# A change to a kernel

A Trainium2 kernel in raw Bass. Each change is traced through the code before it is run; then its result is given, and at the end why.

## The inputs

From the reference program:

~~~python
kernel_name = 'mk_seq_preln_d1_jaxref_r4_7b5705'
_drawn_inputs = setup_inputs
def setup_inputs(seed: int=0):
    np.random.seed(seed)
    _w = jnp.asarray
    def _L0_attn_setup():
        import jax, jax.numpy as jnp
        import numpy as np
        D_MODEL = 512
        N_HEADS = 32
        N_KV_HEADS = 8
        D_K = D_MODEL // N_HEADS
        REPS = N_HEADS // N_KV_HEADS
        B, S = (2, 512)
        key = jax.random.key(seed)
        ks = jax.random.split(key, 6)
        sd = 1.0 / np.sqrt(D_MODEL)
        return {'x': jax.random.normal(ks[0], (B, S, D_MODEL), jnp.float32), 'Wq': jax.random.normal(ks[1], (D_MODEL, N_HEADS * D_K), jnp.float32) * sd, 'bq': jnp.zeros((N_HEADS * D_K,), jnp.float32), 'Wk': jax.random.normal(ks[2], (D_MODEL, N_KV_HEADS * D_K), jnp.float32) * sd, 'bk': jnp.zeros((N_KV_HEADS * D_K,), jnp.float32), 'Wv': jax.random.normal(ks[3], (D_MODEL, N_KV_HEADS * D_K), jnp.float32) * sd, 'bv': jnp.zeros((N_KV_HEADS * D_K,), jnp.float32), 'Wo': jax.random.normal(ks[4], (N_HEADS * D_K, D_MODEL), jnp.float32) * sd, 'bo': jnp.zeros((D_MODEL,), jnp.float32)}
    _L0_attn_in = _L0_attn_setup()
    def _L0_ffn_setup():
        import jax, jax.numpy as jnp
        import numpy as np
        NUM_EXPERTS_PER_TOK = 2
        key = jax.random.key(seed)
        k1, k2, k3, k4 = jax.random.split(key, 4)
        B, S, D, O, E = (4, 512, 512, 512, 8)
        x = jax.random.normal(k1, (B, S, D), dtype=jnp.float32)
        gate_w = jax.random.normal(k2, (E, D), dtype=jnp.float32) * (1.0 / np.sqrt(D))
        expert_w = jax.random.normal(k3, (E, O, D), dtype=jnp.float32) * (1.0 / np.sqrt(D))
        expert_b = jax.random.normal(k4, (E, O), dtype=jnp.float32) * 0.01
        return {'x': x, 'gate_w': gate_w, 'expert_w': expert_w, 'expert_b': expert_b}
    _L0_ffn_in = _L0_ffn_setup()
    _d = {'L0_attn_x': _L0_attn_in['x'], 'L0_attn_Wq': _L0_attn_in['Wq'], 'L0_attn_bq': _L0_attn_in['bq'], 'L0_attn_Wk': _L0_attn_in['Wk'], 'L0_attn_bk': _L0_attn_in['bk'], 'L0_attn_Wv': _L0_attn_in['Wv'], 'L0_attn_bv': _L0_attn_in['bv'], 'L0_attn_Wo': _L0_attn_in['Wo'], 'L0_attn_bo': _L0_attn_in['bo'], 'L0_ffn_gate_w': _L0_ffn_in['gate_w'], 'L0_ffn_expert_w': _L0_ffn_in['expert_w'], 'L0_ffn_expert_b': _L0_ffn_in['expert_b']}
    _x0 = _d['L0_attn_x']
    _d['L0_attn_x'] = jax.random.normal(jax.random.fold_in(jax.random.key(seed), 1), (1, 2048, 512), dtype=_x0.dtype)
    del _x0
    return _d
def setup_inputs(seed=0):
    import zlib
    import numpy as np
    out = dict(_drawn_inputs(seed))
    spreads = {'L0_attn_bq': (0.0, 0.312),
     'L0_attn_bk': (0.0, 0.8),
     'L0_attn_bv': (0.0, 0.1),
     'L0_attn_bo': (0.0, 0.1)}
    factors = {'L0_ffn_expert_b': 8.0}
    for name, (base, spread) in spreads.items():
        noise = np.random.default_rng([zlib.crc32(name.encode()), seed]).standard_normal(out[name].shape)
        drawn = base * np.exp(spread * noise) if base else spread * noise
        out[name] = jnp.asarray(drawn.astype(out[name].dtype))
    for name, factor in factors.items():
        out[name] = (out[name] * factor).astype(out[name].dtype)
    return out
~~~

## The kernel

This version passes the check below. Parts that the changes do not touch are left out, as marked.

~~~python
from contextlib import ExitStack
import concourse.bass as bass
from concourse import mybir
ALU = mybir.AluOpType
ACT = mybir.ActivationFunctionType
AX = mybir.AxisListType
F32 = mybir.dt.float32
BF16 = mybir.dt.bfloat16
U32 = mybir.dt.uint32
F32R = mybir.dt.float32r
P = 128
EPS = 1e-5
def preln_attention_moe(nc, x, Wq, bq, Wk, bk, Wv, bv, Wo, bo, gate_w, expert_w, expert_b, out):
    _, T, D = x.shape
    E = gate_w.shape[1]
    KVD = Wk.shape[1]
    DK = 16
    G = KVD // DK
    REP = D // KVD
    KD = D // P
    CH = 512
    NC = T // CH
    TT = CH // P
    NKT = T // P
    NKC = T // CH
    N = G * NC
    SCALE = DK ** -0.5
    CROW = 3 * DK
    ROWS = CROW + 2
    HALVES = (0, 64)
    NQD = NKD = 3 * len(HALVES)
    PROJ = [(0, 0)] + [(0, u) for u in range(1, 5)] + [(c, 0) for c in range(1, NC)]
    EARLY = len(PROJ)
    PROJ += [(c, u) for c in range(1, NC) for u in range(1, 5)]
    PROJ_BANK = [u if p < EARLY else [0, 1, 6, 7][u - 1] for p, (c, u) in enumerate(PROJ)]
    SLOTS = 4
    KSLOTS = 4
    SPLIT, MAX_T = 9, 10
    PRING = 16
    UNITS = NKT * REP
    SBANKS = [0, 1, 7]
    RING = [("score", u) for u in range(UNITS)]
    RING.insert(REP * 3, ("outputs", 0))
    RING.insert(REP * (MAX_T + 1) + 1, ("maxima", 0))
    assert len(RING) % len(SBANKS) == 0
    MUNITS = REP * TT * NKC // 2
    AHEAD = MUNITS - 2 * SPLIT
    def maximum_of(i, kt):
        return (i + 1, AHEAD + 2 * kt) if kt < SPLIT else (i + 2, 2 * (kt - SPLIT))
    NS = 2 * T // P + E - 1
    SR = 4
    slots_x = nc.dram_tensor("slots_x", [NS * P, D], F32).ap()
    slots_y = nc.dram_tensor("slots_y", [NS * P, D], F32).ap()
    q_parts = nc.dram_tensor("q_parts", [2, D, T], F32).ap()
    k_parts = nc.dram_tensor("k_parts", [2, KVD, T], F32).ap()
    heads_out = nc.dram_tensor("heads_out", [NC, P, TT, G + 1, REP * DK], F32).ap()
    x_t = x.rearrange("a (n p) d -> p (a n) d", p=P)
    out_t = out.rearrange("a (n p) d -> p (a n) d", p=P)
    with ExitStack() as ctx:
        def sb(name, shape, dt=F32):
            return ctx.enter_context(nc.sbuf_tensor(name, shape, dt))
        def sem(name):
            return ctx.enter_context(nc.semaphore(name))
        bank = ctx.enter_context(nc.psum_tensor("bank", [P, 8, CH], F32))
        v_cur = sb("v_cur", [P, NKT, 2 * DK])
        wg_sb = sb("wg_sb", [P, KD, E])
        be_sb = sb("be_sb", [P, D])
        ident = sb("ident", [P, P])
        bq_sb = sb("bq_sb", [P, KD])
        bk_sb = sb("bk_sb", [P, 1])
        bo_sb = sb("bo_sb", [P, D])
        ones = sb("ones", [P, P])
        before = sb("before", [P, P])
        before_tile = sb("before_tile", [P, NKT + 1, E])
        upto = sb("upto", [P, E, E])
        rev = sb("rev", [P, NKT, E])
        steps128 = sb("steps128", [P, E, NKT])
        slot_no = sb("slot_no", [1, NS, E])
        stats = sb("stats", [P, TT, 6])
        mv = sb("mv", [P, TT, 2])
        std = sb("std", [P, TT])
        rstd = sb("rstd", [P, TT])
        mv2 = sb("mv2", [P, NKT, 2])
        std2 = sb("std2", [P, NKT])
        rstd2 = sb("rstd2", [P, NKT])
        eps_sb = sb("eps_sb", [P, 1])
        table_warm = sb("table_warm", [P, 2])
        max_kc = sb("max_kc", [P, MUNITS])
        max_q = sb("max_q", [P, REP * TT])
        shift = sb("shift", [REP * TT, 2, P], F32R)
        o_acc = sb("o_acc", [P, CH])
        o_rec = sb("o_rec", [P, TT, REP, 1])
        o_norm = sb("o_norm", [P, TT, REP, DK])
        gates = sb("gates", [P, NKT, E])
        g_w = sb("g_w", [P, 2, NKT, 1])
        slot_i = sb("slot_i", [P, 2, NKT], U32)
        expert_i = sb("expert_i", [1, NS], U32)
        g_pad = sb("g_pad", [P, 2, P])
        g_padT = sb("g_padT", [P, 2, P])
        def in_turn(*turns):
            made = []
            for turn in turns:
                with ExitStack() as stack:
                    made.append([stack.enter_context(nc.sbuf_tensor(name, shape, dt)) for name, shape, dt in turn])
            return made
        (xT, parts, qf), = in_turn(
            [("xT", [P, NC, KD, CH], F32), ("parts", [P, 5, 2, CH], F32R), ("qf", [P, 5, CH], F32)])
        with nc.sbuf_tensor("we_raw", [P, E, KD, D], F32) as we_raw:
            pass
        we_lo = sb("we_lo", [P, E, KD, D], F32R)
        ((wo_raw, wo_hi), (wo_lo,), (xn2, logits, logits2, pick, first, second, chosen, top, g_exp, totals, counts,
                                     tiles_of, grid, grid8, slot_f, expert_cmp, expert_f)) = in_turn(
            [("wo_raw", [P, KD, D], F32), ("wo_hi", [P, KD, D], F32R)],
            [("wo_lo", [P, KD, D], F32R)],
            [("xn2", [P, SR, D], F32),
             ("logits", [P, NKT, E], F32),
             ("logits2", [P, NKT, E], F32),
             ("pick", [P, NKT, E], F32),
             ("first", [P, NKT, E], F32),
             ("second", [P, NKT, E], F32),
             ("chosen", [P, NKT + 1, E], F32),
             ("top", [P, 4, NKT, 1], F32),
             ("g_exp", [P, 3, NKT, 1], F32),
             ("totals", [P, P], F32),
             ("counts", [P, E], F32),
# ... lines 126 to 140 left out
        EA = 4
# ... lines 142 to 249 left out
        def ring_bank(entry):
            return SBANKS[RING.index(entry) % len(SBANKS)]
        B_OUT, B_MAX = ring_bank(("outputs", 0)), ring_bank(("maxima", 0))
        block = ctx.enter_context(nc.Block())
# ... lines 254 to 283 left out
            def place_values(g):
                pool.tensor_copy(v_cur[:, :, 0:DK], v_all[:, :, bass.ds(g * DK, DK)]).then_inc(v_ready, 1)
# ... lines 286 to 303 left out
            def load_expert(e):
                pool.dma_start(we_raw[:, bass.ds(e, 1), :, :].squeeze(1),
                               expert_w[bass.ds(e, 1)].squeeze(0).rearrange("(k p) n -> p k n", p=P)).then_inc(wc_dma, 16)
# ... lines 307 to 336 left out
        def _(sp):
# ... lines 338 to 348 left out
            def wait_first(s, value):
                sp.wait_ge(s, value)
                sp.sem_inc(sp_passed, 1)
            def store_parts(p):
                c, u = PROJ[p]
                sp.wait_ge(parts_ready, p + 1)
                dst = k_parts if u == 0 else q_parts[:, (u - 1) * P:u * P, :]
                sp.dma_start(dst[:, :, c * CH:(c + 1) * CH].rearrange("a p s -> p a s"),
                             parts[:, u, :, :].bitcast(F32)).then_inc(parts_stored, 16)
            def load_keys(g, done):
                src = [k_parts[a].rearrange("(g d) s -> g d s", d=DK)[g] for a in range(2)]
                for r in HALVES:
                    for row, a in ((0, 0), (DK, 0), (2 * DK, 1)):
                        sp.dma_start(k_st[r + row:r + row + DK, g % KSLOTS, :].bitcast(F32), src[a]).then_inc(done, 16)
            def load_queries(j):
                g, qc, slot = j // NC, j % NC, j % SLOTS
                src = [q_parts[a].rearrange("(f d) s -> d f s", d=DK)[:, g * REP:(g + 1) * REP, qc * CH:(qc + 1) * CH]
                       for a in range(2)]
                for r in HALVES:
                    for row, a in ((0, 0), (DK, 1), (2 * DK, 0)):
                        sp.dma_start(q_st[r + row:r + row + DK, slot, :, :].bitcast(F32), src[a]).then_inc(q_dma, 16)
                sp.wait_ge(q_dma, 16 * NQD * (j + 1))
            def place_shift(j):
                sp.wait_ge(neg_ready, 1 + j + 1)
                for r in HALVES:
                    for a in range(2):
                        dst = q_st[r + CROW + a:r + CROW + a + 1, j % SLOTS, :, :].bitcast(F32)
                        sp.dma_start(dst.rearrange("o h (t q) -> o (h t) q", t=TT),
                                     shift[:, a, :].bitcast(F32)).then_inc(shift_dma, 16)
                sp.wait_ge(shift_dma, 1 + 64 * (j + 1))
            def store_heads(i):
                wait_first(onorm_ready, 1 + i + 1)
                slot = i + NC - 1
                dst = heads_out[bass.ds(slot % NC, 1)].squeeze(0)
                sp.dma_start(dst[:, :, bass.ds(slot // NC, 1), :].squeeze(2),
                             o_norm[:, :, :, :].rearrange("p t h d -> p t (h d)")).then_inc(o_dma, 16)
# ... lines 385 to 398 left out
            for i in range(N - 2):
                store_heads(i)
                place_shift(i + 1)
                if i + SLOTS < N:
                    sp.wait_ge(s_full, UNITS * (i + 1))
                    if i % NC == NC - 1 and i // NC + KSLOTS < G:
                        load_keys(i // NC + KSLOTS, kr_dma)
                        sp.wait_ge(kr_dma, 16 * NKD * (i // NC + KSLOTS))
                    load_queries(i + SLOTS)
            def load_heads(c):
                src = heads_out[bass.ds(c, 1)].squeeze(0)
                sp.dma_start(at[:, bass.ds((c + 1) % 2, 1), :, :].squeeze(1),
                             src[:, :, 1:G + 1, :].rearrange("p t g f -> p t (g f)")).then_inc(at_dma, 16)
# ... lines 412 to 423 left out
            with sp.Fori(2, NC) as c:
                wait_first(at_full, TT * (c - 1))
                wait_first(at_dma, 16 * c)
                load_heads(c)
            def load_slots(s, b):
                sp.dma_start(xs[:, b, :], slots_x[bass.ds(s * P, P), :]).then_inc(xs_dma[b], 16)
            def store_slots(s, b):
                wait_first(y_evac, SR + s + 1)
                sp.dma_start(slots_y[bass.ds(s * P, P), :], ys[:, b, :]).then_inc(ys_dma[b], 16)
            for b in range(SR):
                sp.wait_ge(sc_dma[b], 32 * (NKT // SR))
            for b in range(SR):
                load_slots(b, b)
            with sp.Fori(0, (NS - SR) // SR) as m:
                for b in range(SR):
                    wait_first(xt_full, m * SR + b + 1)
                    load_slots((m + 1) * SR + b, b)
                    store_slots(m * SR + b, b)
            for s in range((NS - SR) // SR * SR, NS):
                if s + SR < NS:
                    sp.wait_ge(xt_full, s + 1)
                    load_slots(s + SR, s % SR)
                store_slots(s, s % SR)
            with sp.Fori(0, NKT) as n:
                wait_first(sum2, SR + n + 1)
                sp.dma_start(out_t[:, bass.ds(n, 1), :], x2_all[:, bass.ds(n, 1), :]).then_inc(out_dma, 16)
            sp.wait_ge(out_dma, 16 * NKT)
        @block.scalar
        def _(act):
            for s, n in ((t_evac, 2), (p_ready, 3)):
                act.sem_inc(s, n)
            act.wait_ge(x_ready, 2)
            act.dma_start(wk_sb[:, :, :], Wk.rearrange("(k p) n -> p k n", p=P)).then_inc(wa_dma, 16)
            act.dma_start(wq_sb[:, :, :], Wq.rearrange("(k p) n -> p k n", p=P)).then_inc(wa_dma, 16)
            act.dma_start(wv_sb[:, :, :], Wv.rearrange("(k p) n -> p k n", p=P)).then_inc(wa_dma, 16)
            act.dma_start(bq_sb[:, :], bq).then_inc(wa_dma, 16)
            act.dma_start(bk_sb[:, :], bk).then_inc(wa_dma, 16)
            for t in range(TT):
                act.dma_start(bv_sb[:, t, :], bv.partition_broadcast(P)).then_inc(wa_dma, 16)
            act.wait_ge(consts, 1)
            def deviation(c):
                act.wait_ge(mv_ready, c + 1)
                act.activation(std[:, :], mv[:, :, 1], ACT.Sqrt, bias=eps_sb[:, 0:1]).then_inc(std_ready, 1)
            def evacuate_transposes(c):
                for t in range(TT):
                    act.wait_ge(t_full, c * TT + t + 1)
                    act.activation(xT[:, c, :, t * P:(t + 1) * P],
                                   bank[:, 6 + t % 2, :].rearrange("p (k s) -> p k s", k=KD),
                                   ACT.Copy).then_inc(t_evac, 1)
            def evacuate_projection(p):
                u = PROJ[p][1]
                act.wait_ge(proj_full, p + 1)
                bias = bk_sb[:, 0:1] if u == 0 else bq_sb[:, u - 1:u]
                act.activation(qf[:, u, :], bank[:, PROJ_BANK[p], :], ACT.Identity, bias=bias).then_inc(proj_evac, 1)
                act.wait_ge(proj_evac, p + 1)
                act.activation(parts[:, u, 0, :], qf[:, u, :], ACT.Copy).then_inc(hi_ready, 1)
            act.activation(table_warm[:, 0:1], eps_sb[:, :], ACT.Sqrt)
            deviation(0)
            evacuate_transposes(0)
            act.wait_ge(wa_dma, 16 * 9)
            deviation(1)
            for p in range(5):
                evacuate_projection(p)
            for c in range(1, NC):
                evacuate_transposes(c)
                if c < NC - 1:
                    deviation(c + 1)
                act.wait_ge(parts_stored, 16 * (4 + c))
                evacuate_projection(4 + c)
            for p in range(EARLY, len(PROJ)):
                if PROJ[p][1] == 1:
                    act.wait_ge(parts_stored, 16 * p)
                evacuate_projection(p)
                if p == EARLY + 3:
                    act.wait_ge(wo_dma, 16)
                    act.activation(wo_hi[:, :, :], wo_raw[:, :, :], ACT.Copy).then_inc(wo_split, 1)
                    act.activation(table_warm[:, 1:2], eps_sb[:, :], ACT.Exp)
            def copy_outputs(i):
                act.wait_ge(pv_done, PRING // REP + NKT * i)
                act.activation(o_acc[:, :], bank[:, 6, :], ACT.Copy).then_inc(o_ready, 1)
            with act.Fori(0, N) as i:
                for u in range(UNITS):
                    if u == 3:
                        copy_outputs(i)
                    act.wait_ge(s_full, UNITS * i + u + 1)
                    if u % REP == 0:
                        act.wait_ge(pv_done, NKT * i + u // REP + 1)
                    act.activation(probs[:, u % PRING, :], bank[:, ring_bank(("score", u)), :],
                                   ACT.Exp, scale=SCALE).then_inc(p_ready, 1)
            copy_outputs(N)
            def hi(dst, src):
                return act.activation(dst, src, ACT.Copy)
            def expert_hi(e):
                hi(we_hi[:, bass.ds(e, 1), :, :].squeeze(1), we_raw[:, bass.ds(e, 1), :, :].squeeze(1)).then_inc(we_split, 1)
            def attention_hi(n, t):
                act.wait_ge(at_full, n + 1)
                hi(atT_hi[:, t % 2, :, :], bank[:, 2 + t % 2, :].rearrange("p (k s) -> p k s", k=KD)).then_inc(at_hi, 1)
            def gate_evac(g, t):
                act.wait_ge(gt_full, g + 1)
                act.activation(xgT[:, t % 2, :, :], bank[:, t % 2, :].rearrange("p (k s) -> p k s", k=KD),
                               ACT.Copy).then_inc(gt_evac, 1)
            def logits_evac(k):
                act.wait_ge(lg_full, k + 1)
                act.activation(lgT[:, :], bank[0:E, 6, :], ACT.Copy).then_inc(lgT_ready, 1)
            def chunk(c, with_gate, last):
                for t in range(TT):
                    if not (last and t == TT - 1):
                        attention_hi(TT * c + t + 1, t + 1)
                    if with_gate:
                        gate_evac(TT * (c - 1) + t, t)
                        if t == 0 and not (isinstance(c, int) and c == 1):
                            logits_evac(c - 2)
                    if t == 1:
                        expert_hi(c)
                act.wait_ge(mv2_ready, c + 1)
                act.activation(std2[:, bass.ds(TT * c, TT)], mv2[:, bass.ds(TT * c, TT), 1],
                               ACT.Sqrt, bias=eps_sb[:, 0:1]).then_inc(std2_ready, 1)
            act.wait_ge(wc_dma, 16 * (3 + E))
            act.wait_ge(pv_done, PRING // REP + NKT * N)
            attention_hi(0, 0)
            chunk(0, False, False)
            chunk(1, True, False)
            with act.Fori(2, NC - 1) as c:
                chunk(c, True, False)
            chunk(NC - 1, True, True)
            for t in range(TT):
                gate_evac(TT * (NC - 1) + t, t)
                if t == 0:
                    logits_evac(NC - 2)
            logits_evac(NC - 1)
            act.wait_ge(gl_full, 1)
            def transposed_hi(q, b):
                act.wait_ge(xt_full, q + 1)
                hi(x2T_hi[:, b, :, :], bank[:, 5 + b, :].rearrange("p (k s) -> p k s", k=KD)).then_inc(xt_hi, 1)
            def output_evac(s, b):
                act.wait_ge(y_full, s + 1)
                act.wait_ge(ys_dma[b], 16 * (s // SR) + 16)
                act.activation(ys[:, b, :], bank[:, b, :], ACT.Copy).then_inc(y_evac, 1)
            act.wait_ge(gd_ready, 1)
            act.activation(g_exp[:, 1, :, :], g_exp[:, 0, :, :], ACT.Exp).then_inc(ge_ready, 1)
            for e in range(EA, E):
                expert_hi(e)
            with act.Fori(0, NKT // 2) as m:
                for b in range(2):
                    act.wait_ge(gT_full, 2 * m + b + 1)
                    act.activation(g_padT[:, b, :], bank[:, 7, b * P:(b + 1) * P], ACT.Copy).then_inc(gT_evac, 1)
            def slot_step(s, b):
                if not (isinstance(s, int) and s == NS - 1):
                    transposed_hi(s + 1, (b + 1) % 2)
                output_evac(s, b)
            transposed_hi(0, 0)
            with act.Fori(0, NS // SR) as m:
                for b in range(SR):
                    slot_step(m * SR + b, b)
            for s in range(NS // SR * SR, NS):
                slot_step(s, s % SR)
        @block.tensor
        def _(pe):
            pe.wait_ge(ident_ready, 1)
            pe.wait_ge(consts, 4)
            def transpose_chunk(c):
                for t in range(TT):
                    pe.wait_ge(xn_ready, c * TT + t + 1)
                    pe.wait_ge(t_evac, c * TT + t + 1)
                    for k in range(KD):
                        mm = pe.transpose(bank[:, 6 + t % 2, k * P:(k + 1) * P], xn[:, t, k * P:(k + 1) * P], ident[:, :])
                    mm.then_inc(t_full, 1)
            def projection_step(p, k):
                c, u = PROJ[p]
                before_p = [q for q in range(p) if PROJ_BANK[q] == PROJ_BANK[p]]
                if k == 0 and before_p:
                    pe.wait_ge(proj_evac, before_p[-1] + 1)
                w = wk_sb[:, k, :] if u == 0 else wq_sb[:, k, (u - 1) * P:u * P]
                mm = pe.matmul(bank[:, PROJ_BANK[p], :], w, xT[:, c, k, :], start=(k == 0), stop=(k == KD - 1))
                if k == KD - 1:
                    mm.then_inc(proj_full, 1)
# ... lines 600 to 617 left out
            def max_half(j, m, q):
                h, qt, half = m // (2 * TT), m // 2 % TT, m % 2
                if q == 0:
                    pe.wait_ge(m_done, MUNITS * j + m + 1)
                r = HALVES[q]
                return pe.matmul(bank[:, 2 + 2 * (m % 2) + q, :], q_st[r:r + CROW, j % SLOTS, h, qt * P:(qt + 1) * P],
                                 k_st[r:r + CROW, j // NC % KSLOTS, (2 * half + q) * CH:(2 * half + q + 1) * CH],
                                 start=True, stop=True)
            def max_unit(j, m):
                max_half(j, m, 0)
                max_half(j, m, 1).then_inc(m_full, 1)
            def max_transpose(j):
                pe.wait_ge(maxq_ready, j + 1)
                pe.transpose(bank[0:REP * TT, B_MAX, 0:P], max_q[:, :], ident[:, :]).then_inc(mT_full, 1)
            def ring_bank_free(i, entry):
                r = RING.index(entry) - len(SBANKS)
                kind, u = RING[r]
                if r < 0:
                    pe.wait_ge(p_ready, UNITS * i + u - UNITS + len(SBANKS) + 1)
                elif kind == "score":
                    pe.wait_ge(p_ready, len(SBANKS) + UNITS * i + u + 1)
                elif kind == "outputs":
                    pe.wait_ge(onorm_ready, 2 + i)
                else:
                    pe.wait_ge(neg_ready, min(i, N - 2) + 3)
            def score_unit(i, u):
                kt, h = u // REP, u % REP
                ring_bank_free(i, ("score", u))
                r = HALVES[h % 2]
                pe.matmul(bank[:, ring_bank(("score", u)), :], k_st[r:r + ROWS, i // NC % KSLOTS, kt * P:(kt + 1) * P],
                          q_st[r:r + ROWS, i % SLOTS, h, :], start=True, stop=True).then_inc(s_full, 1)
            def value_product(i, kt, part):
                if part == 0:
                    pe.wait_ge(p_ready, len(SBANKS) + UNITS * i + REP * (kt + 1))
                half = slice(part * CH // 2, (part + 1) * CH // 2)
                for h in range(REP):
                    mm = pe.matmul(bank[32 * h:32 * h + 32, 6, half], v_cur[:, kt, :],
                                   probs[:, (REP * kt + h) % PRING, half],
                                   start=(kt == 0 and part == 0), stop=(kt == NKT - 1 and part == 1),
                                   skip_group_check=True)
                if part == 1:
                    mm.then_inc(pv_done, 1)
            def output_transpose(i):
                pe.wait_ge(o_ready, i + 1)
                if i == N:
                    pe.wait_ge(p_ready, len(SBANKS) + UNITS * N)
                else:
                    ring_bank_free(i, ("outputs", 0))
                for t in range(TT):
                    mm = pe.transpose(bank[:, B_OUT, t * P:(t + 1) * P], o_acc[:, t * P:(t + 1) * P], ident[:, :])
                mm.then_inc(oT_full, 1)
            steps = [(p, k) for p in range(EARLY, len(PROJ)) for k in range(KD)]
            ALONE = 14
            for p, k in steps[:ALONE]:
                projection_step(p, k)
            pe.wait_ge(proj_evac, EARLY)
            pe.wait_ge(v_evac, NC)
            pe.wait_ge(k0_dma, 16 * NKD)
            pe.wait_ge(ones_ready, 16 * KSLOTS * len(HALVES))
            pe.wait_ge(q_dma, 16 * NQD)
            rest, units = len(steps) - ALONE, MUNITS + AHEAD
            for n in range(units):
                j, m = divmod(n, MUNITS)
                if n == MUNITS:
                    pe.wait_ge(q_dma, 16 * NQD * 2)
                max_unit(j, m)
                if n == MUNITS + 1:
                    done = [q for q, _ in steps[:ALONE + n * rest // units] if PROJ_BANK[q] == B_MAX]
                    pe.wait_ge(proj_evac, done[-1] + 1)
                    max_transpose(0)
                if (n + 1) * rest // units > n * rest // units:
                    p, k = steps[ALONE + n * rest // units]
                    if n > MUNITS and k == 0 and PROJ_BANK[p] == B_MAX:
                        pe.wait_ge(neg_ready, 1 + 1)
                    projection_step(p, k)
            pe.wait_ge(proj_evac, len(PROJ))
            def attention_step(i, kt):
                j, m = maximum_of(i, kt)
                with_max = j < N
                if kt == 0:
                    pe.wait_ge(shift_dma, 1 + 64 * (i + 1))
                if kt == SPLIT and with_max:
                    pe.wait_ge(q_dma, 16 * NQD * (j + 1))
                    if j == NC:
                        pe.wait_ge(kr_dma, 16 * NKD * (KSLOTS - 1))
                    elif j % NC == 0 and j // NC >= KSLOTS:
                        pe.wait_ge(kr_dma, 16 * NKD * (j // NC))
                def values(part):
                    if kt >= 1:
                        if kt == 1 and part == 0:
                            pe.wait_ge(v_ready, i // NC + 1)
                            pe.wait_ge(o_ready, i + 1)
                        value_product(i, kt - 1, part)
                    elif i > 0:
                        value_product(i - 1, NKT - 1, part)
                if with_max:
                    max_unit(j, m)
                score_unit(i, REP * kt)
                score_unit(i, REP * kt + 1)
                values(0)
                if with_max:
                    max_unit(j, m + 1)
                score_unit(i, REP * kt + 2)
                score_unit(i, REP * kt + 3)
                values(1)
                if kt == 2:
                    output_transpose(i)
                if kt == MAX_T and i < N - 1:
                    ring_bank_free(i, ("maxima", 0))
                    max_transpose(i + 1)
            for i in range(N):
                for kt in range(NKT):
                    attention_step(i, kt)
            for part in range(2):
                value_product(N - 1, NKT - 1, part)
            output_transpose(N)
            def product(out_, lhs, rhs, first=True, last=True):
                terms = [(lhs[0], rhs[0]), (lhs[1], rhs[0]), (lhs[0], rhs[1])]
                for q, (a, w) in enumerate(terms):
                    for k in range(KD):
                        mm = pe.matmul(out_, a(k), w(k), start=(q == 0 and k == 0), stop=(q == 2 and k == KD - 1))
                return mm
            pe.wait_ge(m_done, 2 + MUNITS * N)
            pe.wait_ge(o_ready, N + 1)
            pe.wait_ge(p_ready, len(SBANKS) + UNITS * N)
            pe.wait_ge(wlo_ready, 1)
            def transpose_attention(n, t, half):
                pe.wait_ge(at_evac, n + 1)
                for k in range(KD):
                    mm = pe.transpose(bank[:, 2 + t % 2, k * P:(k + 1) * P], at[:, half, t, k * P:(k + 1) * P], ident[:, :])
                mm.then_inc(at_full, 1)
            def gate_transpose(g):
                pe.wait_ge(xg_ready, g + 1)
                pe.wait_ge(gt_evac, g + 1)
                for k in range(KD):
                    mm = pe.transpose(bank[:, g % 2, k * P:(k + 1) * P], xg[:, g % 2, k * P:(k + 1) * P], ident[:, :])
                mm.then_inc(gt_full, 1)
            def gate_logits(g):
                k, t = g // TT, g % TT
                if t == 0 and k > 0:
                    pe.wait_ge(lgT_ready, k)
                pe.wait_ge(gt_evac, 2 + g + 1)
                for d in range(KD):
                    mm = pe.matmul(bank[0:E, 6, t * P:(t + 1) * P], wg_sb[:, d, :], xgT[:, g % 2, d, :],
                                   start=(d == 0), stop=(d == KD - 1))
                if t == TT - 1:
                    mm.then_inc(lg_full, 1)
            def logits_back(k):
                pe.wait_ge(lgT_ready, k + 1)
                for t in range(TT):
                    n = k * TT + t
                    mm = pe.transpose(bank[:, 7, n * E:(n + 1) * E], lgT[:, t * P:(t + 1) * P], ident[0:E, 0:E])
                return mm
            def attention_chunk(c, half):
                for t in range(TT):
                    n, g = c * TT + t, (c - 1) * TT + t
                    if c < NC:
                        if t < TT - 1:
                            transpose_attention(n + 1, t + 1, half)
                        elif c < NC - 1:
                            pe.wait_ge(at_dma, 16 * (c + 2))
                            transpose_attention(n + 1, 0, 1 - half)
                        pe.wait_ge(at_evac, 2 + n + 1)
                        pe.wait_ge(x2_ready, n + 1)
                        product(bank[:, 4 + t % 2, :],
                                [lambda k: atT_hi[:, t % 2, k, :], lambda k: atT_lo[:, t % 2, k, :]],
                                [lambda k: wo_hi[:, k, :], lambda k: wo_lo[:, k, :]]).then_inc(wo_full, 1)
                    if c >= 1:
                        gate_transpose(g)
                        if g >= 1:
                            gate_logits(g - 1)
                        if t == 2 and c >= 2:
                            logits_back(c - 2)
            pe.wait_ge(onorm_ready, N + 2)
            pe.wait_ge(at_dma, 16)
            transpose_attention(0, 0, 1)
            pe.wait_ge(wc_dma, 16 * (3 + E))
            for c in range(NC + 1):
                attention_chunk(c, (c + 1) % 2)
            gate_logits(NKT - 1)
            logits_back(NC - 1).then_inc(gl_full, 1)
            def transpose_x(q, b, src):
                pe.wait_ge(xt_evac, q + 1)
                for k in range(KD):
                    mm = pe.transpose(bank[:, 5 + b, k * P:(k + 1) * P], src[:, k * P:(k + 1) * P], ident[:, :])
                mm.then_inc(xt_full, 1)
            def halves(b):
                return [lambda k: x2T_hi[:, b, k, :], lambda k: x2T_lo[:, b, k, :]]
            pe.wait_ge(chosen_ready, 1)
            pe.matmul(bank[:, 4, 256:256 + P], chosen[:, 0:NKT, :].rearrange("p n e -> p (n e)"), ones[:, :],
                      start=True, stop=True).then_inc(tot_full, 1)
            pe.wait_ge(tot_ready, 1)
            pe.matmul(bank[:, 4, 0:P + E], before[:, :], chosen[:, :, :].rearrange("p n e -> p (n e)"),
                      start=True, stop=False)
            pe.matmul(bank[:, 4, 0:P + E], totals[:, :], before_tile[:, :, :].rearrange("p n e -> p (n e)"),
                      start=False, stop=True).then_inc(rank_full, 1)
            with pe.Fori(0, NKT // 2) as m:
# ... lines 815 to 821 left out
            def transpose_slots(s, b):
                pe.wait_ge(xs_dma[b], 16 * (s // SR) + 16)
                transpose_x(s, b % 2, xs[:, b, :])
            def slot_step(s, b):
                expert = pe.value_load(expert_i[0:1, bass.ds(s, 1)], min_val=0, max_val=E - 1)
                if not (isinstance(s, int) and s == NS - 1):
                    transpose_slots(s + 1, (b + 1) % SR)
                pe.wait_ge(xt_evac, 2 + s + 1)
                pe.wait_ge(y_evac, s + 1)
                product(bank[:, b, :], halves(b % 2),
                        [lambda k: we_hi[:, bass.ds(expert, 1), k, :].squeeze(1),
                         lambda k: we_lo[:, bass.ds(expert, 1), k, :].squeeze(1)]).then_inc(y_full, 1)
# ... lines 834 to 843 left out
        def _(dve):
# ... lines 845 to 849 left out
            dve.memset(eps_sb[:, :], EPS).then_inc(consts, 1)
            dve.memset(v_cur[:, :, DK:2 * DK], 1.0).then_inc(consts, 1)
            dve.memset(g_pad[:, :, :], 0.0).then_inc(consts, 1)
            dve.memset(be_sb[:, :], 0.0).then_inc(consts, 1)
            dve.wait_ge(ident_ready, 1)
            dve.reduce_sum(gates[:, 0, :], ident[:, :].rearrange("p (n e) -> p e n", e=E), AX.X).then_inc(consts, 1)
            dve.wait_ge(consts, 5)
            dve.tensor_copy(before_tile[:, :, :], gates[:, 0:1, :].to_broadcast([P, NKT + 1, E])).then_inc(eye_ready, 1)
            def chain(s, base):
                n = [0]
                def link(ins):
                    n[0] += 1
                    ins.then_inc(s, 1)
                    dve.wait_ge(s, base + n[0])
                    dve.sem_inc(dve_passed, 1)
                return link
            STEPS_N = TT * 2 + 1
            def normalise_chunk(c):
                link = chain(step_n, STEPS_N * c)
                for t in range(TT):
                    dve.wait_ge(x_ready, t + 1 if c == 0 else TT + c)
                    link(dve.bn_stats(stats[:, t, :], x_all[:, bass.ds(c * TT + t, 1), :].squeeze(1)))
                for t in range(TT):
                    link(dve.bn_aggr(mv[:, t, :], stats[:, t, :]))
                dve.sem_inc(mv_ready, 1)
                dve.wait_ge(std_ready, c + 1)
                link(dve.reciprocal(rstd[:, :], std[:, :]))
                if c > 0:
                    dve.wait_ge(t_full, TT * c)
                for t in range(TT):
                    dve.tensor_scalar(xn[:, t, :], x_all[:, bass.ds(c * TT + t, 1), :].squeeze(1), mv[:, t, 0:1],
                                      rstd[:, t:t + 1], ALU.subtract, ALU.mult).then_inc(xn_ready, 1)
            def evacuate_values(c):
                dve.wait_ge(v_full, c + 1)
                dve.tensor_tensor(v_all[:, c * TT:(c + 1) * TT, :], bank[:, 5, :].rearrange("p (t n) -> p t n", t=TT),
                                  bv_sb[:, :, :], ALU.add).then_inc(v_evac, 1)
            normalise_chunk(0)
            for c in range(1, NC):
                normalise_chunk(c)
                evacuate_values(c - 1)
            evacuate_values(NC - 1)
            def reduce_unit(j, m):
                dve.wait_ge(m_full, MUNITS * j + m + 1)
                dve.reduce_max(max_kc[:, m:m + 1], bank[:, 2 + 2 * (m % 2):4 + 2 * (m % 2), :].rearrange("p a s -> p (a s)"),
                               AX.X).then_inc(m_done, 1)
            def combine_max(j):
                dve.wait_ge(m_done, 2 + MUNITS * (j + 1))
                dve.reduce_max(max_q[:, :], max_kc[:, :].rearrange("p (r c) -> p r c", c=2),
                               AX.X).then_inc(maxq_ready, 1)
            def make_shift(j, part):
                maxima = bank[0:REP * TT, B_MAX, 0:P]
                if part == 0:
                    dve.wait_ge(mT_full, j + 1)
                    dve.wait_ge(shift_dma, 1 + 64 * j)
                    dve.tensor_scalar(shift[:, 0, :], maxima, -1.0, None, ALU.mult).then_inc(step_m, 1)
                else:
                    dve.wait_ge(step_m, j + 1)
                    dve.scalar_tensor_tensor(shift[:, 1, :], maxima, -1.0, shift[:, 0, :].bitcast(F32),
                                             ALU.mult, ALU.subtract).then_inc(neg_ready, 1)
            def normalise(i):
                dve.wait_ge(oT_full, i + 1)
                dve.wait_ge(o_dma, 1 + 16 * i)
                o = bank[:, B_OUT, :].rearrange("p (t h f) -> p t h f", t=TT, h=REP)
                dve.reciprocal(o_rec[:, :, :, :], o[:, :, :, DK:DK + 1]).then_inc(rec_ready, 1)
                dve.wait_ge(rec_ready, i + 1)
                dve.tensor_tensor(o_norm[:, :, :, :], o[:, :, :, 0:DK], o_rec[:, :, :, :].to_broadcast([P, TT, REP, DK]),
                                  ALU.mult).then_inc(onorm_ready, 1)
            for m in range(MUNITS):
                reduce_unit(0, m)
            combine_max(0)
            dve.wait_ge(maxq_ready, 1)
            for m in range(AHEAD):
                reduce_unit(1, m)
                if 2 <= m < 4:
                    make_shift(0, m - 2)
            def round_(i):
                last = isinstance(i, int) and i == N - 1
                for kt in range(NKT):
                    for half in range(2):
                        j, m = maximum_of(i, kt)
                        if not isinstance(i, int) or j < N:
                            reduce_unit(j, m + half)
                        if kt == 3 and half == 0:
                            normalise(i)
                        if kt == MAX_T + 1 and half == 0 and not last:
                            make_shift(i + 1, 0)
                            make_shift(i + 1, 1)
                    if kt == SPLIT and last:
                        dve.wait_ge(wo_split, 1)
                        dve.tensor_tensor(wo_lo[:, :, :], wo_raw[:, :, :], wo_hi[:, :, :],
                                          ALU.subtract).then_inc(wlo_ready, 1)
                    if kt == SPLIT - 1 and not last:
                        combine_max(i + 1)
                        dve.wait_ge(maxq_ready, i + 2)
            with dve.Fori(0, N - 2) as i:
                round_(i)
            round_(N - 2)
            round_(N - 1)
            normalise(N)
            def expert_lo(e):
                dve.wait_ge(we_split, e + 1)
                dve.tensor_tensor(we_lo[:, bass.ds(e, 1), :, :].squeeze(1), we_raw[:, bass.ds(e, 1), :, :].squeeze(1),
                                  we_hi[:, bass.ds(e, 1), :, :].squeeze(1), ALU.subtract).then_inc(elo_ready, 1)
            def attention_lo(n, t):
                dve.wait_ge(at_hi, n + 1)
                dve.tensor_tensor(atT_lo[:, t % 2, :, :], bank[:, 2 + t % 2, :].rearrange("p (k s) -> p k s", k=KD),
                                  atT_hi[:, t % 2, :, :], ALU.subtract).then_inc(at_evac, 1)
            STEPS_C = TT * 2 + 2
            def gate_tile(g, t):
                dve.wait_ge(gt_evac, g + 1)
                dve.sem_inc(dve_passed, 1)
                dve.tensor_scalar(xg[:, t % 2, :], x2_all[:, bass.ds(g, 1), :].squeeze(1),
                                  mv2[:, bass.ds(g, 1), 0], rstd2[:, bass.ds(g, 1)],
                                  ALU.subtract, ALU.mult).then_inc(xg_ready, 1)
            def deviations(c):
                dve.wait_ge(std2_ready, c)
                dve.reciprocal(rstd2[:, bass.ds(TT * (c - 1), TT)], std2[:, bass.ds(TT * (c - 1), TT)]).then_inc(step_c, 1)
                dve.wait_ge(step_c, STEPS_C * c)
                dve.sem_inc(dve_passed, 1)
            def attention_chunk(c, with_gate, last):
                base = STEPS_C * c
                def passed(step):
                    dve.wait_ge(step_c, base + step)
                    dve.sem_inc(dve_passed, 1)
                for t in range(TT):
                    if not (last and t == TT - 1):
                        attention_lo(c * TT + t + 1, t + 1)
                    if with_gate:
                        if t == 0:
                            deviations(c)
                        gate_tile(TT * (c - 1) + t, t)
                    tile = x2_all[:, bass.ds(c * TT + t, 1), :].squeeze(1)
                    dve.wait_ge(wo_full, TT * c + t + 1)
                    dve.wait_ge(xb_ready, TT * c + t + 1)
                    dve.tensor_tensor(tile, bank[:, 4 + t % 2, :], tile, ALU.add).then_inc(x2_ready, 1)
                    if t > 0:
                        passed(2 * t - 1)
                        dve.bn_aggr(mv[:, t - 1, :], stats[:, t - 1, :]).then_inc(step_c, 1)
                    dve.wait_ge(x2_ready, 2 + TT * c + t + 1)
                    dve.sem_inc(dve_passed, 1)
                    dve.bn_stats(stats[:, t, :], tile).then_inc(step_c, 1)
                    if t == 2:
                        expert_lo(c)
                passed(2 * TT - 1)
                dve.bn_aggr(mv[:, TT - 1, :], stats[:, TT - 1, :]).then_inc(step_c, 1)
                passed(2 * TT)
                dve.tensor_copy(mv2[:, bass.ds(c * TT, TT), :], mv[:, :, :]).then_inc(step_c, 1)
                passed(2 * TT + 1)
                dve.sem_inc(mv2_ready, 1)
            attention_lo(0, 0)
            attention_chunk(0, False, False)
            with dve.Fori(1, NC - 1) as c:
                attention_chunk(c, True, False)
            attention_chunk(NC - 1, True, True)
            deviations(NC)
            for t in range(TT):
                gate_tile(TT * (NC - 1) + t, t)
            def normalise_tile(n, b):
                dve.tensor_scalar(xn2[:, b, :], x2_all[:, bass.ds(n, 1), :].squeeze(1),
                                  mv2[:, bass.ds(n, 1), 0], rstd2[:, bass.ds(n, 1)],
                                  ALU.subtract, ALU.mult).then_inc(xn2_ready, 1)
            def transposed_lo(q, b):
                dve.wait_ge(xt_hi, q + 1)
                dve.tensor_tensor(x2T_lo[:, b, :, :], bank[:, 5 + b, :].rearrange("p (k s) -> p k s", k=KD),
                                  x2T_hi[:, b, :, :], ALU.subtract).then_inc(xt_evac, 1)
# ... lines 1015 to 1021 left out
            def choose(src, a, mask):
                link(dve.reduce_max(top[:, 2 * a, :, :].squeeze(2), src[:, :, :], AX.X))
                link(dve.tensor_tensor(pick[:, :, :], src[:, :, :], top[:, 2 * a, :, :].to_broadcast(tok), ALU.is_equal))
                link(dve.tensor_tensor(pick[:, :, :], pick[:, :, :], rev[:, :, :], ALU.mult))
                link(dve.reduce_max(top[:, 2 * a + 1, :, :].squeeze(2), pick[:, :, :], AX.X))
                link(dve.tensor_tensor(mask[:, :, :], rev[:, :, :], top[:, 2 * a + 1, :, :].to_broadcast(tok),
                                       ALU.is_equal))
# ... lines 1029 to 1063 left out
            def gate_columns(n, b):
                dve.tensor_copy(g_pad[:, b, 0:E], gates[:, bass.ds(n, 1), :].squeeze(1)).then_inc(gw_ready, 1)
            def add_bias(n, b):
                tile = x2_all[:, bass.ds(n, 1), :].squeeze(1)
                dve.wait_ge(bias_full, n + 1)
                dve.tensor_tensor(tile, bank[:, b, :], tile, ALU.add).then_inc(bias_done, 1)
            gate_columns(0, 0)
            gate_columns(1, 1)
            for n in range(NKT):
                if n + 2 < NKT and n + 2 >= SR:
                    dve.wait_ge(sc_dma[(n + 2) % SR], 32 * ((n + 2) // SR))
                    dve.sem_inc(dve_passed, 1)
# ... lines 1076 to 1093 left out
_INS = ["L0_attn_x", "L0_attn_Wq", "L0_attn_bq", "L0_attn_Wk", "L0_attn_bk", "L0_attn_Wv", "L0_attn_bv",
        "L0_attn_Wo", "L0_attn_bo", "L0_ffn_gate_w", "L0_ffn_expert_w", "L0_ffn_expert_b"]
def kernel(**inputs):
# ... lines 1097 to 1101 left out
    for name in _INS:
# ... lines 1103 to 1111 left out
        args.append(nc.dram_tensor(f"in_{name}", a.shape, mybir.dt.from_np(a.dtype), kind="ExternalInput").ap())
    out = nc.dram_tensor("out_y", arrays["in_L0_attn_x"].shape, F32, kind="ExternalOutput").ap()
# ... lines 1114 to 1117 left out
~~~

## The check

Each version is built for the chip and then run in the instruction-level simulator with its race detector on. The run must end, and the outputs must be finite and agree with the reference within bounds. A version can fail by a data race, a semaphore race, a deadlock, NaN or inf, wrong values, a read of memory that it has not written, or a refusal by the build. The simulator fills memory that was never written with NaN and refuses most reads of bytes that still belong to an earlier tile. The race detector takes semaphore waits and drains, with what follows from them, as order. Queue order serves between TensorE's matmuls and transposes, except in the row-tile case below; on another engine it does not order a compute instruction's write after an earlier compute instruction's read, whatever the distance. It also counts as data races, when nothing orders them, two engines on one PSUM bank and 32-partition quadrant, reads included; two matmuls from different row tiles of one tiling mode into one bank and quadrant; and two Pool instructions in which different Q7 cores both read or both write the same 16 partitions, the cores being counted from each operand's start partition. A wait on an engine's compute instruction covers its earlier compute instructions. Most reads of SBUF or PSUM bytes last written under another tensor's name are refused, padding included.

## Change 1, to the kernel above

~~~diff
--- before.py
+++ after.py
@@ -35,12 +35,13 @@
     PROJ_BANK = [u if p < EARLY else [0, 1, 6, 7][u - 1] for p, (c, u) in enumerate(PROJ)]
     SLOTS = 4
     KSLOTS = 4
+    BEHIND = 2
     SPLIT, MAX_T = 9, 10
     PRING = 16
     UNITS = NKT * REP
     SBANKS = [0, 1, 7]
     RING = [("score", u) for u in range(UNITS)]
-    RING.insert(REP * 3, ("outputs", 0))
+    RING.insert(REP * 4, ("outputs", 0))
     RING.insert(REP * (MAX_T + 1) + 1, ("maxima", 0))
     assert len(RING) % len(SBANKS) == 0
     MUNITS = REP * TT * NKC // 2
@@ -503,7 +504,7 @@
                 act.activation(o_acc[:, :], bank[:, 6, :], ACT.Copy).then_inc(o_ready, 1)
             with act.Fori(0, N) as i:
                 for u in range(UNITS):
-                    if u == 3:
+                    if u == REP * (BEHIND - 1) + 3:
                         copy_outputs(i)
                     act.wait_ge(s_full, UNITS * i + u + 1)
                     if u % REP == 0:
@@ -703,13 +704,13 @@
                     elif j % NC == 0 and j // NC >= KSLOTS:
                         pe.wait_ge(kr_dma, 16 * NKD * (j // NC))
                 def values(part):
-                    if kt >= 1:
-                        if kt == 1 and part == 0:
+                    if kt >= BEHIND:
+                        if kt == BEHIND and part == 0:
                             pe.wait_ge(v_ready, i // NC + 1)
                             pe.wait_ge(o_ready, i + 1)
-                        value_product(i, kt - 1, part)
+                        value_product(i, kt - BEHIND, part)
                     elif i > 0:
-                        value_product(i - 1, NKT - 1, part)
+                        value_product(i - 1, NKT + kt - BEHIND, part)
                 if with_max:
                     max_unit(j, m)
                 score_unit(i, REP * kt)
@@ -720,7 +721,7 @@
                 score_unit(i, REP * kt + 2)
                 score_unit(i, REP * kt + 3)
                 values(1)
-                if kt == 2:
+                if kt == BEHIND + 1:
                     output_transpose(i)
                 if kt == MAX_T and i < N - 1:
                     ring_bank_free(i, ("maxima", 0))
@@ -728,8 +729,9 @@
             for i in range(N):
                 for kt in range(NKT):
                     attention_step(i, kt)
-            for part in range(2):
-                value_product(N - 1, NKT - 1, part)
+            for kt in range(NKT - BEHIND, NKT):
+                for part in range(2):
+                    value_product(N - 1, kt, part)
             output_transpose(N)
             def product(out_, lhs, rhs, first=True, last=True):
                 terms = [(lhs[0], rhs[0]), (lhs[1], rhs[0]), (lhs[0], rhs[1])]
@@ -929,7 +931,7 @@
                         j, m = maximum_of(i, kt)
                         if not isinstance(i, int) or j < N:
                             reduce_unit(j, m + half)
-                        if kt == 3 and half == 0:
+                        if kt == 4 and half == 0:
                             normalise(i)
                         if kt == MAX_T + 1 and half == 0 and not last:
                             make_shift(i + 1, 0)
~~~

### Trace

1. The diff, hunk by hunk.
   - Constants: `BEHIND = 2` is new. `("outputs", 0)` moves from RING index 12 to 16, which touches `ring_bank` and B_OUT.
   - Scalar: `copy_outputs(i)` moves from u 3 to u 7 (bank 6, `o_acc`, `pv_done`, `o_ready`).
   - Tensor `values`: the lag grows from one key tile to two (`probs`, `v_cur`, bank 6, and the `v_ready` and `o_ready` waits).
   - Tensor: `output_transpose(i)` moves from kt 2 to kt 3.
   - Tail: two value products instead of one before `output_transpose(N)`.
   - Vector: `normalise(i)` moves from kt 3 to kt 4.

2. Numbers: T=2048, NKT=16, REP=4, UNITS=64, NC=4, G=8, N=32. RING holds 64 scores and two inserts, 66 entries, divisible by 3. Scores 0..15 have indices 0..15, outputs has 16, and scores 16..43 have 17..44. Maxima has 45 and scores 44..63 have 46..65. So B_OUT = SBANKS[1] = bank 1 (it was bank 0), and B_MAX = SBANKS[0] = bank 0, as before.

3. Does issue order on the tensor queue match the ring? Step kt=3 issues scores 12..15, then the transposes, then step 4 starts with score 16. That matches indices 12..17. Step 10 ends with score 43, then the maxima transpose, then score 44, which also matches.

4. Who guards bank 1 around the transposes? `ring_bank_free(i, ("outputs", 0))` takes r = 13, score 13, and waits `p_ready` >= 3+64i+14, so the exp of score 13 has read bank 1. The next user is index 19, score 18. Its r is 16, kind outputs, so it waits `onorm_ready` >= 2+i. With the base of 1 that every other `onorm_ready` wait assumes, `normalise(i)` has finished. No two engines meet in bank 1, and scores from row halves 0 and 64 are separated from the full-height transpose by the same waits.

5. Wrap of the ring: score 0 has r=-3, RING[63] = score 61. The wait is `p_ready` >= 64i+61-64+3+1 = 64i+1. After exp 61 of round i-1 the value is 3+64(i-1)+62 = 64i+1. Exact. For i=0 the seed 3 satisfies it.

6. Is the four-tile `probs` ring long enough for the new lag? Exp of tile kt waits `pv_done` >= 16i+kt+1. The `PRING // REP` terms imply a seed of 4, and the increment itself lies in left-out lines. Product (i,kt-4) brings the count to 4+16i+kt-3, the same number. So the slot being overwritten has been read.
   Progress: product kt-4 is issued in step kt-2, before the scores of kt. Product (i,kt-2) needs `p_ready` >= 3+64i+4(kt-1), meaning exps through tile kt-2, and those wait only for product kt-6. No cycle.

7. Cross-round products: kt=0 gives 16+0-2 = 14 and kt=1 gives 15, both for i-1. Their probs slots are (56+h)%16 = 8..11 and 12..15. In round i, exp tiles 0 and 1 write slots 0..7 after products 12 and 13. Exp tile 2 writes 8..11 after wait 16i+3, which is product 14 done. Exp tile 3 uses 16i+4, product 15 done. The order holds. In round 0 neither branch runs for kt 0 and 1, and product (0,0) comes at kt=2.

8. Could `copy_outputs` at u=7 stall the machine? It waits `pv_done` >= 4+16i, product (i-1,15), whose part 1 follows score 7 in step 1. Score 6 needs exp 3 and score 7 needs exp 4, while the scalar engine has run exps 0..6 before the copy. The product is therefore reachable. Step 2 then issues score 8 (needs exp 5) and score 9 (exp 6), then waits `o_ready` >= i+1, which the copy supplies. Score 10 needs exp 7, after the copy. Round 0 passes on the seed of 4. No deadlock.

9. Bank 6: does product (i,0) with `start` overwrite what the copy still reads? The `o_ready` wait now sits at kt == BEHIND, part 0, exactly before product (i,0). Product (i-1,15) came one step earlier. Start flags still depend on the product's own kt, so each quadrant is cleared once per round, in part 0, and part 1 finds clear bits and overwrites.

10. `o_acc` reuse: `copy_outputs(i+1)` writes it after `pv_done` reaches 4+16(i+1). That product is issued behind `output_transpose(i)` on the tensor engine. The Trainium skill says matmuls complete in program order, so the transposes have read `o_acc`.

11. Vector side in round i: it reduces tiles 0..3, then kt 4 half 0, then `normalise(i)`, then half 1. `oT_full` i+1 comes from the end of step 3. Reduce (4,0) needs the max unit opening step 4, whose predecessors are reduced. Max unit (4,1) needs only unit (3,1) reduced. Score 18 follows and needs `normalise`, which nothing later blocks. `o_dma` >= 1+16i needs `store_heads(i-1)`, issued from the previous round's normalise. In round 31 the reduces are skipped on both engines and `normalise` remains.

12. `v_cur` at a group change, i=4: products (3,14) and (3,15) still read the old group in steps 0 and 1. The tensor engine waits `v_ready` >= 2 at kt 2, before product (4,0). The wait guarding the Pool copy in `place_values(1)` lies in left-out lines. A guard on `pv_done` or `o_ready` remains sound, since both follow the product wherever it is issued; the rest is not visible.

13. Key, query and shift slots are read only by scores and max units, whose placement is unchanged. The value products touch none of them, so the SP waits on `s_full` keep their meaning.

14. Tail: products (31,14) and (31,15) wait `p_ready` 3+64*31+60 and +64. Exp tile 15 needs only product 11. `pv_done` ends at 4+16*32, which releases `copy_outputs(N)`. `output_transpose(N)` waits `o_ready` N+1 and all exps, then writes bank 1. `normalise(N)` reads bank 1. The later gate transposes in banks 0 and 1 come behind `pe.wait_ge(onorm_ready, N + 2)`.
    Early phase: bank 1 projections are evacuated before `attention_step`, by `proj_evac` >= len(PROJ).

15. Round 0 still copies the leftover projection in bank 6, and `store_heads(0)` puts it at group index 0, outside the `1:G + 1` that `load_heads` reads. Its values are those from before, only passed through bank 1.

16. Weighing: every consumer moved together with its producer, and the ring derives its waits from RING. The riskiest access is the tile-2 exp writing the probs of product (i-1,14), closed by `act.wait_ge(pv_done, NKT * i + u // REP + 1)`. What remains is the unseen Pool guard on `v_cur`. The forecast is a pass.

Verdict before the run: it passes the check (chance of passing: 88 in 100).

### Result

The version passed the check. It also gave the right result on a Trainium2 chip.

## Why change 1 passed

A near version deadlocked:

~~~text
DeadlockException: Deadlock detected!
simulate(): machine quiescent with 41 timeline(s) still parked — deadlock:
  core 0 I-1583: parked on SemWait { wait: SyncWait { sync_type: semaphore, id: 132, ant_name: Some("s_full"), wait_mode: sem_ge_reg, wait_value: None, wait_reg: Some("Activation_tmp_1580") }, receive_overhead_ns: 4 }
  core 0 I-15851: parked on SemWait { wait: SyncWait { sync_type: semaphore, id: 136, ant_name: Some("m_full"), wait_mode: sem_ge_reg, wait_value: None, wait_reg: Some("DVE_tmp_15848") }, receive_overhead_ns: 7 }
[cut]
~~~

From that version to this one:

~~~diff
--- before.py
+++ after.py
@@ -722,5 +722,5 @@
                 score_unit(i, REP * kt + 3)
                 values(1)
-                if kt == 2:
+                if kt == BEHIND + 1:
                     output_transpose(i)
                 if kt == MAX_T and i < N - 1:
~~~

The deciding rule comes from the code. The tensor stream is issued in order, so `output_transpose(i)` must stand after the RING entry three places before its own, and before the one three places after it.

With `RING.insert(REP * 4, ("outputs", 0))` the entry has index 16. `ring_bank_free` looks three entries back, to score 13, and waits for `p_ready` >= 3 + 64i + 14. Scores 12 to 15 are issued in step 3, so `if kt == BEHIND + 1:` places the transposes just after them and before score 16.

The near version kept `if kt == 2:`. There, in round 0, only scores 0 to 11 have been issued, so `p_ready` can reach 15 while the wait asks for 17. The tensor engine would stop before issuing the score it waits for.

The message fits: I-1583, with an Activation register, is parked on `s_full`, likely for score 12. I-15851, with a DVE register, is parked on `m_full`, likely for the first max unit of step 3. The tensor engine's own wait falls in the cut part. In the kernel before the change, the entry had index 12 and waited for score 9, already issued in step 2.

The longer value lag holds too: the exp's `pv_done` wait covers product kt-4, which is issued in step kt-2.

The trace in hindsight. The forecast was right. Step 3 decided it by matching issue order to RING indices 12 to 17, and step 4 gave the wait on score 13. Together they cover the point where the near version stopped, though the trace did not say that kt 2 would hang. Steps 6 to 10 close the `probs`, bank 6 and `o_acc` risks.

Step 6 inferred the `pv_done` seed of 4, step 4 the `onorm_ready` base of 1, and step 12 left the Pool guard on `v_cur` open. The pass shows no race or deadlock from these in the simulator, and the chip run gave the right result; the left-out lines themselves remain unseen.

To carry over. When an entry is moved in a list from which bank waits are derived, find the entry `len(SBANKS)` places earlier and check that the in-order engine issues it before the moved operation's wait.
